# A change to a kernel

A Trainium2 kernel in Tile for eight cores. Each change is traced through the code before it is run; then its result is given, and at the end why.

## The inputs

From the reference program:

~~~python
kernel_name = 'mk_xattn_ffn_d1_seqx_r4_a539ad'
_drawn_inputs = setup_float32
def setup_float32(seed: int=0):
    np.random.seed(seed)
    _w = jnp.asarray
    def _rec_inputs():
        import jax
        import jax.numpy as jnp
        _rk = jax.random.key(0)
        x = 0.0003765 + 1 * jax.random.normal(jax.random.fold_in(_rk, 1), (8, 256, 512), jnp.float32)
        _lenS = 256 - jax.random.randint(jax.random.fold_in(_rk, 7), (8,), 0, max(1, 256 // 4) + 1, jnp.int32)
        _lenS2 = 256 - jax.random.randint(jax.random.fold_in(_rk, 8), (8,), 0, max(1, 256 // 4) + 1, jnp.int32)
        _ctx_2048P = jax.random.normal(jax.random.fold_in(_rk, 11), (8, 16, 512), jnp.float32)
        _ctx_2048c = jax.random.dirichlet(jax.random.fold_in(_rk, 511), 0.3 * jnp.ones((16,), jnp.float32), (8, 256))
        _ctx_2048t = jnp.einsum('bsk,bkd->bsd', _ctx_2048c, _ctx_2048P)
        _ctx_2048t = _ctx_2048t * jax.lax.rsqrt(jnp.mean(jnp.square(_ctx_2048t)) + 1e-12) * 0.953939
        ctx_2048 = -0.000292821 + 1.00034 * (_ctx_2048t + 0.3 * jax.random.normal(jax.random.fold_in(_rk, 611), (8, 256, 512), jnp.float32))
        return (x, ctx_2048)
    x, ctx_2048 = _rec_inputs()
    def _L0_xattn_setup():
        import jax, jax.numpy as jnp
        import numpy as np
        key = jax.random.key(0)
        k1, k2, k3, k4, k5 = jax.random.split(key, 5)
        B, D_MODEL, L = (2, 256, 512)
        HEAD_DIM = 8
        H = D_MODEL // HEAD_DIM
        return {'k': jax.random.normal(k1, (B, D_MODEL, L), dtype=jnp.float32), 'v': jax.random.normal(k2, (B, D_MODEL, L), dtype=jnp.float32), 'q': jax.random.normal(k3, (B, D_MODEL, L), dtype=jnp.float32), 'ssm_kernel': jax.random.normal(k4, (H, L), dtype=jnp.float32), 'D': jax.random.normal(k5, (H,), dtype=jnp.float32), 'head_dim': HEAD_DIM}
    _L0_xattn_all = _L0_xattn_setup()
    _L0_xattn_in = {k: v for k, v in _L0_xattn_all.items() if k in ('ssm_kernel', 'D')}
    del _L0_xattn_all
    def _L0_ffn_setup():
        import jax, jax.numpy as jnp
        import numpy as np
        HIDDEN = 512
        INTER = 2048
        BATCH, LOCAL_SEQ = (2, 1024)
        key = jax.random.key(0)
        k1, k2, k3 = jax.random.split(key, 3)
        h_shard = jax.random.normal(k1, (BATCH, LOCAL_SEQ, HIDDEN), dtype=jnp.float32)
        w_gate_up = jax.random.normal(k2, (2 * INTER, HIDDEN), dtype=jnp.float32) * 0.02
        w_down = jax.random.normal(k3, (HIDDEN, INTER), dtype=jnp.float32) * 0.02
        return {'h_shard': h_shard, 'w_gate_up': w_gate_up, 'w_down': w_down}
    _L0_ffn_all = _L0_ffn_setup()
    _L0_ffn_in = {k: v for k, v in _L0_ffn_all.items() if k in ('w_gate_up', 'w_down')}
    del _L0_ffn_all
    return {'x': x, 'ctx_2048': ctx_2048, 'L0_xattn_ssm_kernel': _L0_xattn_in['ssm_kernel'], 'L0_xattn_D': _L0_xattn_in['D'], 'L0_ffn_w_gate_up': _L0_ffn_in['w_gate_up'], 'L0_ffn_w_down': _L0_ffn_in['w_down']}
def setup_float32(seed=0):
    import zlib
    import numpy as np
    out = dict(_drawn_inputs(seed))
    spreads = {}
    factors = {'L0_ffn_w_gate_up': 8.0, 'L0_ffn_w_down': 8.0}
    for name, (base, spread) in spreads.items():
        noise = np.random.default_rng([zlib.crc32(name.encode()), seed]).standard_normal(out[name].shape)
        drawn = base * np.exp(spread * noise) if base else spread * noise
        out[name] = jnp.asarray(drawn.astype(out[name].dtype))
    for name, factor in factors.items():
        out[name] = (out[name] * factor).astype(out[name].dtype)
    return out
def setup_inputs():
    return {k: jnp.asarray(v).astype(jnp.bfloat16) for k, v in setup_float32(0).items()}
~~~

## The kernel

This version passes the check below.

~~~python
import concourse.bass as bass
from concourse import mybir
from concourse.masks import make_identity
BF16 = mybir.dt.bfloat16
F32 = mybir.dt.float32
ALU = mybir.AluOpType
ACTF = mybir.ActivationFunctionType
EPS = 1e-5
GROUPS = [list(range(8))]
def input_shard_spec():
    ax = ("core_a", "core_b", "hbm")
    return {
        "x": (None, ax, None),
        "ctx_2048": (None, ax, None),
        "L0_xattn_ssm_kernel": (ax, None),
        "L0_xattn_D": (ax,),
        "L0_ffn_w_gate_up": (ax, None),
        "L0_ffn_w_down": (None, ax),
    }
def raw(ap, offset, dims):
    return bass.AP(tensor=ap.tensor, offset=ap.offset + offset, ap=[list(ap.ap[0])] + dims)
def kernel(tc, ins, outs):
    nc = tc.nc
    out = outs[0]
    x = ins["x"][:, :, :].rearrange("(t b) q l -> t q b l", t=2)
    ctx = ins["ctx_2048"][:, :, :].rearrange("(t b) q l -> t q b l", t=2)
    sk, dd = ins["L0_xattn_ssm_kernel"], ins["L0_xattn_D"]
    wgu = ins["L0_ffn_w_gate_up"][:, :].rearrange("(c p) h -> c p h", p=128)
    wd = ins["L0_ffn_w_down"][:, :].rearrange("(c p) i -> p c i", p=128)
    E = mybir.EngineType
    with tc.manual_schedule(engines={E.PE, E.Activation, E.DVE, E.Pool, E.SP}), tc.sbuf_pool(name="sbuf", bufs=1) as sb, tc.psum_pool(name="psum", bufs=1) as ps, \
            tc.tile_pool(name="dram", bufs=1, space=bass.MemoryType.DRAM) as dr:
        def tile(name, shape, dt=BF16, **kw):
            return sb.tile(shape, dt, name=name, **kw)
        def bank(name, shape, dt, tag, bufs):
            return ps.tile(shape, dt, name=name, tag=tag, bufs=bufs)
        ident = tile("ident", [128, 128])
        ctx_sb = [tile(f"ctx{t}", [128, 512]) for t in range(2)]
        x_sb = [tile(f"x{t}", [128, 512]) for t in range(2)]
        wg_sb = [tile(f"wg{c}", [128, 512]) for c in range(4)]
        wd_sb = tile("wd_sb", [128, 4, 256])
        d_bc = tile("d_bc", [128, 4])
        zero = tile("zero", [128, 512])
        pad = dr.tile([4, 256], BF16, name="pad")
        toepA = tile("toepA", [128, 4, 384])
        toep0 = tile("toep0", [128, 4, 128])
        mhalf = tile("mhalf", [128, 1], F32)
        scr = tile("scr", [128, 1])
        z4 = tile("z4", [4, 128])
        nc.gpsimd.memset(z4[:], 0.0)
        nc.vector.memset(zero[:], 0.0)
        ska, pa = sk[:], pad[:]
        nc.sync.dma_start(out=ctx_sb[0][:], in_=ctx[0])
        nc.sync.dma_start(out=pad[:, 128:256], in_=sk[:, 0:128])
        nc.sync.dma_start(out=x_sb[0][:], in_=x[0])
        nc.sync.dma_start(out=wg_sb[0][:], in_=wgu[0])
        nc.sync.dma_start(out=toepA[:], in_=bass.AP(tensor=ska.tensor, offset=ska.offset + 1,
                                                    ap=[[1, 128], [512, 4], [1, 384]]))
        nc.gpsimd.dma_start(out=pad[:, 0:128], in_=z4[:])
        make_identity(nc, ident[:])
        nc.gpsimd.dma_start(out=d_bc[:], in_=bass.AP(tensor=dd[:].tensor, offset=dd[:].offset, ap=[[0, 128], [1, 4]]))
        nc.gpsimd.memset(mhalf[:], -0.5)
        nc.scalar.activation(scr[:], zero[:, 0:1], ACTF.Silu)
        nc.scalar.dma_start(out=toep0[:], in_=bass.AP(tensor=pa.tensor, offset=pa.offset + 1,
                                                      ap=[[1, 128], [256, 4], [1, 128]]))
        nc.sync.dma_start(out=wg_sb[1][:], in_=wgu[1])
        nc.sync.dma_start(out=ctx_sb[1][:], in_=ctx[1])
        for c in range(2, 4):
            nc.sync.dma_start(out=wg_sb[c][:], in_=wgu[c])
        nc.sync.dma_start(out=x_sb[1][:], in_=x[1])
        nc.sync.dma_start(out=wd_sb[:], in_=wd)
        wp = bank("wp", [128, 512], F32, "yp", 3)
        def warm(n, cols=512):
            for _ in range(n):
                nc.tensor.matmul(wp[:, 0:cols], zero[:, 0:128], zero[:, 0:cols], start=True, stop=True)
        wgT = [tile(f"wgT{c}", [128, 4, 128]) for c in range(4)]
        wdT = tile("wdT", [128, 2, 512])
        wgA = [tile(f"wgA{c}", [128, 8, 512]) for c in range(4)]
        wdA = tile("wdA", [128, 8, 1024])
        cols = [(0, 0, 512), (1, 0, 256), (1, 256, 256)]
        every = [tile(f"every{k}", [128, 8, n]) for k, (_, _, n) in enumerate(cols)]
        fin = [tile(f"fin{k}", [128, n]) for k, (_, _, n) in enumerate(cols)]
        k2 = [tile(f"k2_{t}", [128, 16, 64]) for t in range(2)]
        q2 = [tile(f"q2_{t}", [128, 16, 64]) for t in range(2)]
        kv = [tile(f"kv_{t}", [128, 16, 144]) for t in range(2)]
        x2 = [tile(f"x2_{t}", [128, 512], F32) for t in range(2)]
        xnT = [tile(f"xnT_{t}", [128, 4, 128]) for t in range(2)]
        hT = [tile(f"hT_{t}", [128, 16, 128]) for t in range(2)]
        with tc.collective(replica_groups=GROUPS, sems=8,
                           shared_outs=[a[:] for a in wgA] + [wdA[:]] + [e[:] for e in every]) as cc:
            def broadcast(k, dst, src):
                inc = cc.remote_dma_broadcast_einops(dst, src, remote_sem=cc.sems[k], repeat="R p f -> S p R f")
                cc.wait_inc(cc.sems[k], inc, acquire=[dst])
            def transpose4(src):
                pt = bank("pt", [128, 4, 128], BF16, "mix", 3)
                for b in range(4):
                    nc.tensor.transpose(pt[:, b, :], src(b), ident[:])
                return pt
            def rstd(stats, tag):
                mv = tile(f"mv{tag}", [128, 2], F32)
                ve = tile(f"ve{tag}", [128, 1], F32)
                rs = tile(f"rs{tag}", [128, 1], F32)
                nc.vector.bn_aggr(out=mv[:], in_=stats)
                nc.vector.tensor_scalar(out=ve[:], in0=mv[:, 1:2], scalar1=EPS, scalar2=None, op0=ALU.add)
                nc.gpsimd.tensor_tensor(out=rs[:], in0=ve[:], in1=mhalf[:], op=ALU.pow)
                return mv, rs
            V, A, G = nc.vector, nc.scalar, nc.gpsimd
            S = {}
            def k_rev(t, eng):
                S["cr", t] = tile(f"cr{t}", [128, 4, 128])
                eng.tensor_copy(out=S["cr", t][:], in_=raw(ctx_sb[t][:], 127, [[128, 4], [-1, 128]]))
            def k_tr(t):
                pt = transpose4(lambda b: S["cr", t][:, b, :])
                S["k", t] = pt[:].rearrange("p a (h e) -> p (a h) e", h=4)
            def k_main(t):
                V.tensor_copy(out=k2[t][:, :, 0:32], in_=S["k", t])
            def k_dup(t):
                A.copy(out=k2[t][:, :, 32:48], in_=S["k", t][:, :, 0:16])
            def k_sq(t):
                A.activation(kv[t][:, :, 0:32], k2[t][:, :, 0:32], ACTF.Square)
            def k_mul(t, d, eng):
                n = 32 if d < 4 else 16
                eng.tensor_mul(out=kv[t][:, :, d * 32:d * 32 + n], in0=k2[t][:, :, 0:n], in1=k2[t][:, :, d * 4:d * 4 + n])
            def q_stats(t):
                st = tile(f"sta{t}", [128, 6], F32)
                V.bn_stats(out=st[:], in_=x_sb[t][:])
                S["q", t] = rstd(st[:], f"a{t}")
            def q_norm(t):
                mv, rs = S["q", t]
                S["qn", t] = tile(f"qn{t}", [128, 512])
                V.tensor_scalar(out=S["qn", t][:], in0=x_sb[t][:], scalar1=mv[:, 0:1], scalar2=rs[:],
                                op0=ALU.subtract, op1=ALU.mult)
            def q_tr(t):
                pt = transpose4(lambda b: S["qn", t][:, b * 128:(b + 1) * 128])
                S["qt", t] = pt[:].rearrange("p a (h e) -> p (a h) e", h=4)
            def q_copy(t, half, copy):
                copy(out=q2[t][:, :, half * 32:half * 32 + 32], in_=S["qt", t])
            def w_tr(c):
                S["w", c] = transpose4(lambda b: wg_sb[c][:, b * 128:(b + 1) * 128])
            def w_send(c, copy):
                copy(out=wgT[c][:], in_=S["w", c][:])
                broadcast(c, wgA[c][:], wgT[c][:].rearrange("p a b -> p (a b)"))
            def wd_tr(i):
                S["wd", i] = transpose4(lambda b: wd_sb[:, b, i * 128:(i + 1) * 128])
            def wd_copy(i, copy):
                copy(out=wdT[:, i], in_=S["wd", i][:].rearrange("p a b -> p (a b)"))
            def wd_send():
                broadcast(4, wdA[:], wdT[:].rearrange("p a b -> p (a b)"))
            def toep_diag():
                dI = tile("dI", [128, 4, 128])
                d3 = raw(d_bc[:], 0, [[1, 4], [0, 128]])
                G.tensor_mul(out=dI[:], in0=raw(ident[:], 127, [[0, 4], [-1, 128]]), in1=d3)
                S["dI"] = dI
            def toep_add():
                V.tensor_add(out=toep0[:], in0=toep0[:], in1=S["dI"][:])
            def conv(t, lb, part):
                if part != 1:
                    S["yp", t, lb] = []
                for hp in range(2):
                    if part != 1:
                        S["yp", t, lb].append(bank("yp", [128, 2, 144], F32, "yp", 3))
                    yp = S["yp", t, lb][hp]
                    for hh in range(2):
                        h = hp * 2 + hh
                        for s in range(lb + 1):
                            if (s == lb and part == 0) or (s < lb and part == 1):
                                continue
                            w = toep0[:, h, :] if s == lb else toepA[:, h, (lb - s - 1) * 128:(lb - s) * 128]
                            nc.tensor.matmul(yp[:, hh, :], w, kv[t][:, s * 4 + h, :], start=(hh == 0 and s == 0), stop=(s == lb),
                                             skip_group_check=True)
            def evac(t, lb):
                ys = tile("ys", [128, 4, 4, 48], tag="ys", bufs=4)
                S["y", t, lb] = ys
                for hp in range(2):
                    yp = S["yp", t, lb][hp]
                    hs = slice(2 * hp, 2 * hp + 2)
                    v = yp[:, :, 0:128].rearrange("p h (d e) -> p h d e", d=4)
                    A.copy(out=ys[:, hs, :, 16:48], in_=v)
                    A.copy(out=ys[:, hs, 1:4, 4:16], in_=v[:, :, 1:4, 20:32])
            def prod4(t, lb):
                pr = tile("pr", [128, 8, 128], tag="pr", bufs=5)
                S["pr", t, lb] = pr
                q = q2[t][:, lb * 4:lb * 4 + 4, :]
                for hp in range(2):
                    V.tensor_mul(out=raw(pr[:], 512 + hp * 64, [[32, 2], [16, 2], [1, 16]]),
                                 in0=raw(q, hp * 128 + 16, [[64, 2], [16, 2], [1, 16]]),
                                 in1=raw(S["yp", t, lb][hp][:], 128, [[144, 2], [0, 2], [1, 16]]))
            def prod(t, lb):
                ys = S["y", t, lb]
                pr = S["pr", t, lb]
                q, y, p = q2[t][:, lb * 4:lb * 4 + 4, :], ys[:], pr[:]
                V.tensor_mul(out=raw(p, 0, [[128, 4], [32, 4], [1, 32]]),
                             in0=raw(q, 32, [[-4, 4], [64, 4], [1, 32]]),
                             in1=raw(y, 16, [[44, 4], [192, 4], [1, 32]]))
                V.tensor_mul(out=raw(p, 640, [[128, 3], [32, 4], [1, 32]]),
                             in0=raw(q, 4, [[4, 3], [64, 4], [1, 32]]),
                             in1=raw(y, 64, [[48, 3], [192, 4], [1, 32]]))
            def acc_x(t, half):
                S["acc", t, half] = bank("acc", [128, 256], F32, "acc", 2)
                nc.tensor.matmul(S["acc", t, half][:], ident[:], x_sb[t][:, half * 256:(half + 1) * 256],
                                 start=True, stop=False, skip_group_check=True)
            def red(t, lb):
                acc, col = S["acc", t, lb // 2], (lb % 2) * 128
                for m in range(8):
                    nc.tensor.matmul(acc[:, col:col + 128], S["pr", t, lb][:, m, :], ident[:], start=False,
                                     stop=(m == 7), skip_group_check=True)
            def n_stats(t, half):
                if ("st", t) not in S:
                    S["st", t] = tile(f"stb{t}", [128, 2, 6], F32)
                V.bn_stats(out=S["st", t][:, half, :], in_=S["acc", t, half][:])
            def n_rstd(t):
                S["n", t] = rstd(S["st", t][:], f"b{t}")
            def n_norm(t):
                mv, rs = S["n", t]
                nm = tile(f"nm{t}", [128, 1], F32)
                xn = tile(f"xn{t}", [128, 512])
                S["xn", t] = xn
                V.scalar_tensor_tensor(out=nm[:], in0=mv[:, 0:1], scalar=-1.0, in1=rs[:], op0=ALU.mult, op1=ALU.mult)
                A.activation(xn[:, 256:512], S["acc", t, 1][:], ACTF.Identity, bias=nm[:], scale=rs[:])
                V.tensor_scalar(out=xn[:, 0:256], in0=S["acc", t, 0][:], scalar1=mv[:, 0:1], scalar2=rs[:],
                                op0=ALU.subtract, op1=ALU.mult)
            def n_tr(t):
                pt = transpose4(lambda b: S["xn", t][:, b * 128:(b + 1) * 128])
                A.copy(out=xnT[t][:, 0:2], in_=pt[:, 0:2])
                V.tensor_copy(out=xnT[t][:, 2:4], in_=pt[:, 2:4])
            def n_keep(t):
                for half in range(2):
                    A.copy(out=x2[t][:, half * 256:(half + 1) * 256], in_=S["acc", t, half][:])
            def gate_up(t, g):
                c, gp = g // 2, g % 2
                gu = bank("gu", [128, 2, 2, 128], F32, "mix", 3)
                for u in range(2):
                    for j in range(2):
                        for hb in range(4):
                            nc.tensor.matmul(gu[:, u, j, :], wgA[c][:, 2 * gp + j + 4 * u, hb * 128:(hb + 1) * 128],
                                             xnT[t][:, hb, :], start=(hb == 0), stop=(hb == 3))
                sg = tile("sg", [128, 2, 128], tag="sg", bufs=3)
                A.activation(sg[:], gu[:, 0], ACTF.Silu)
                s = c * 4 + gp * 2
                V.tensor_mul(out=hT[t][:, s:s + 2, :], in0=sg[:], in1=gu[:, 1])
            def down(k):
                t, lo, n = cols[k]
                dn = bank("dn", [128, n], F32, "acc", 2)
                for s in range(16):
                    ib = (s % 4) * 4 + s // 4
                    o = (ib % 2) * 512 + lo
                    nc.tensor.matmul(dn[:], hT[t][:, s, :], wdA[:, ib // 2, o:o + n], start=(s == 0), stop=(s == 15))
                V.tensor_add(out=fin[k][:], in0=dn[:], in1=x2[t][:, lo:lo + n])
                broadcast(5 + k, every[k][:], fin[k][:])
                dst = out[t * 4:t * 4 + 4, :, lo:lo + n].rearrange("b (r q) l -> q b r l", r=8)
                nc.sync.dma_start(out=dst, in_=every[k][:])
            VC, AC, GC = V.tensor_copy, A.copy, G.tensor_copy
            warm(5)
            k_rev(0, V)
            k_tr(0)
            q_stats(0)
            toep_diag()
            k_main(0)
            k_dup(0)
            warm(4)
            k_mul(0, 4, G)
            k_sq(0)
            for d in (1, 2, 3):
                k_mul(0, d, V)
            w_tr(0)
            w_send(0, AC)
            conv(0, 3, 0)
            q_norm(0)
            w_tr(1)
            w_send(1, AC)
            q_tr(0)
            toep_add()
            conv(0, 3, 1)
            q_copy(0, 0, VC)
            q_copy(0, 1, VC)
            k_rev(1, G)
            w_tr(2)
            w_send(2, AC)
            k_tr(1)
            evac(0, 3)
            acc_x(0, 1)
            acc_x(0, 0)
            conv(0, 2, 2)
            k_main(1)
            prod4(0, 3)
            prod(0, 3)
            evac(0, 2)
            conv(0, 1, 2)
            k_dup(1)
            prod4(0, 2)
            prod(0, 2)
            evac(0, 1)
            red(0, 3)
            conv(0, 0, 2)
            prod4(0, 1)
            prod(0, 1)
            red(0, 2)
            evac(0, 0)
            n_stats(0, 1)
            k_mul(1, 4, G)
            w_tr(3)
            prod4(0, 0)
            k_sq(1)
            prod(0, 0)
            red(0, 1)
            q_stats(1)
            k_mul(1, 1, V)
            k_mul(1, 3, G)
            k_mul(1, 2, V)
            q_norm(1)
            q_tr(1)
            red(0, 0)
            n_stats(0, 0)
            n_rstd(0)
            w_send(3, AC)
            conv(1, 3, 2)
            q_copy(1, 0, VC)
            q_copy(1, 1, VC)
            n_norm(0)
            evac(1, 3)
            n_tr(0)
            prod4(1, 3)
            n_keep(0)
            conv(1, 2, 2)
            gate_up(0, 0)
            acc_x(1, 1)
            acc_x(1, 0)
            evac(1, 2)
            prod(1, 3)
            prod4(1, 2)
            conv(1, 1, 2)
            gate_up(0, 1)
            evac(1, 1)
            prod4(1, 1)
            prod(1, 2)
            conv(1, 0, 2)
            red(1, 3)
            wd_tr(0)
            wd_copy(0, AC)
            prod(1, 1)
            gate_up(0, 2)
            evac(1, 0)
            red(1, 2)
            n_stats(1, 1)
            wd_tr(1)
            wd_copy(1, AC)
            wd_send()
            prod4(1, 0)
            prod(1, 0)
            gate_up(0, 3)
            red(1, 1)
            red(1, 0)
            gate_up(0, 4)
            n_stats(1, 0)
            n_rstd(1)
            gate_up(0, 5)
            n_norm(1)
            gate_up(0, 6)
            n_tr(1)
            n_keep(1)
            gate_up(0, 7)
            for g in range(4):
                gate_up(1, g)
            down(0)
            for g in range(4, 8):
                gate_up(1, g)
            down(1)
            down(2)
~~~

## The check

Each version is built for the chip and then run in the instruction-level simulator with its race detector on. The run must end, and the outputs must be finite and agree with the reference within bounds. A version can fail by a data race, a semaphore race, a deadlock, NaN or inf, wrong values, a read of memory that it has not written, or a refusal by the build. The simulator fills memory that was never written with NaN and refuses most reads of bytes that still belong to an earlier tile. Tile gives a tile its slot at its first write; tiles of one tag take their slots in the order in which the code first writes them, while other ready work may be reordered; a deadlock over slots is found when the kernel is built. The race detector takes semaphore waits and drains, with what follows from them, as order. Queue order serves between TensorE's matmuls and transposes, except in the row-tile case below; on another engine it does not order a compute instruction's write after an earlier compute instruction's read, whatever the distance. It also counts as data races, when nothing orders them, two engines on one PSUM bank and 32-partition quadrant, reads included; two matmuls from different row tiles of one tiling mode into one bank and quadrant; and two Pool instructions in which different Q7 cores both read or both write the same 16 partitions, the cores being counted from each operand's start partition. A wait on an engine's compute instruction covers its earlier compute instructions. Most reads of SBUF or PSUM bytes last written under another tensor's name are refused, padding included.

## Change 1, to the kernel above

~~~diff
--- before.py
+++ after.py
@@ -6,6 +6,7 @@
 ALU = mybir.AluOpType
 ACTF = mybir.ActivationFunctionType
 EPS = 1e-5
+MIX, YP = 3, 3
 GROUPS = [list(range(8))]
 def input_shard_spec():
     ax = ("core_a", "core_b", "hbm")
@@ -52,24 +53,24 @@
         ska, pa = sk[:], pad[:]
         nc.sync.dma_start(out=ctx_sb[0][:], in_=ctx[0])
         nc.sync.dma_start(out=pad[:, 128:256], in_=sk[:, 0:128])
-        nc.sync.dma_start(out=x_sb[0][:], in_=x[0])
-        nc.sync.dma_start(out=wg_sb[0][:], in_=wgu[0])
+        nc.sync.dma_start(out=d_bc[:], in_=bass.AP(tensor=dd[:].tensor, offset=dd[:].offset, ap=[[0, 128], [1, 4]]))
         nc.sync.dma_start(out=toepA[:], in_=bass.AP(tensor=ska.tensor, offset=ska.offset + 1,
                                                     ap=[[1, 128], [512, 4], [1, 384]]))
+        nc.sync.dma_start(out=x_sb[0][:], in_=x[0])
         nc.gpsimd.dma_start(out=pad[:, 0:128], in_=z4[:])
         make_identity(nc, ident[:])
-        nc.gpsimd.dma_start(out=d_bc[:], in_=bass.AP(tensor=dd[:].tensor, offset=dd[:].offset, ap=[[0, 128], [1, 4]]))
         nc.gpsimd.memset(mhalf[:], -0.5)
         nc.scalar.activation(scr[:], zero[:, 0:1], ACTF.Silu)
         nc.scalar.dma_start(out=toep0[:], in_=bass.AP(tensor=pa.tensor, offset=pa.offset + 1,
                                                       ap=[[1, 128], [256, 4], [1, 128]]))
-        nc.sync.dma_start(out=wg_sb[1][:], in_=wgu[1])
         nc.sync.dma_start(out=ctx_sb[1][:], in_=ctx[1])
+        for c in range(2):
+            nc.sync.dma_start(out=wg_sb[c][:], in_=wgu[c])
+        nc.sync.dma_start(out=x_sb[1][:], in_=x[1])
         for c in range(2, 4):
             nc.sync.dma_start(out=wg_sb[c][:], in_=wgu[c])
-        nc.sync.dma_start(out=x_sb[1][:], in_=x[1])
         nc.sync.dma_start(out=wd_sb[:], in_=wd)
-        wp = bank("wp", [128, 512], F32, "yp", 3)
+        wp = bank("wp", [128, 512], F32, "yp", YP)
         def warm(n, cols=512):
             for _ in range(n):
                 nc.tensor.matmul(wp[:, 0:cols], zero[:, 0:128], zero[:, 0:cols], start=True, stop=True)
@@ -91,278 +92,414 @@
             def broadcast(k, dst, src):
                 inc = cc.remote_dma_broadcast_einops(dst, src, remote_sem=cc.sems[k], repeat="R p f -> S p R f")
                 cc.wait_inc(cc.sems[k], inc, acquire=[dst])
-            def transpose4(src):
-                pt = bank("pt", [128, 4, 128], BF16, "mix", 3)
-                for b in range(4):
+            def transpose(src, n=4):
+                pt = bank("pt", [128, n, 128], BF16, "mix", MIX)
+                for b in range(n):
                     nc.tensor.transpose(pt[:, b, :], src(b), ident[:])
                 return pt
-            def rstd(stats, tag):
-                mv = tile(f"mv{tag}", [128, 2], F32)
-                ve = tile(f"ve{tag}", [128, 1], F32)
-                rs = tile(f"rs{tag}", [128, 1], F32)
-                nc.vector.bn_aggr(out=mv[:], in_=stats)
-                nc.vector.tensor_scalar(out=ve[:], in0=mv[:, 1:2], scalar1=EPS, scalar2=None, op0=ALU.add)
-                nc.gpsimd.tensor_tensor(out=rs[:], in0=ve[:], in1=mhalf[:], op=ALU.pow)
-                return mv, rs
             V, A, G = nc.vector, nc.scalar, nc.gpsimd
+            VC, AC, GC = V.tensor_copy, A.copy, G.tensor_copy
             S = {}
             def k_rev(t, eng):
                 S["cr", t] = tile(f"cr{t}", [128, 4, 128])
                 eng.tensor_copy(out=S["cr", t][:], in_=raw(ctx_sb[t][:], 127, [[128, 4], [-1, 128]]))
             def k_tr(t):
-                pt = transpose4(lambda b: S["cr", t][:, b, :])
+                pt = transpose(lambda b: S["cr", t][:, b, :])
                 S["k", t] = pt[:].rearrange("p a (h e) -> p (a h) e", h=4)
             def k_main(t):
                 V.tensor_copy(out=k2[t][:, :, 0:32], in_=S["k", t])
             def k_dup(t):
-                A.copy(out=k2[t][:, :, 32:48], in_=S["k", t][:, :, 0:16])
+                V.tensor_copy(out=k2[t][:, :, 32:48], in_=S["k", t][:, :, 0:16])
             def k_sq(t):
                 A.activation(kv[t][:, :, 0:32], k2[t][:, :, 0:32], ACTF.Square)
             def k_mul(t, d, eng):
                 n = 32 if d < 4 else 16
                 eng.tensor_mul(out=kv[t][:, :, d * 32:d * 32 + n], in0=k2[t][:, :, 0:n], in1=k2[t][:, :, d * 4:d * 4 + n])
+            def aggr(name, t, stats):
+                S[name, t] = tile(f"mv{name}{t}", [128, 2], F32)
+                V.bn_aggr(out=S[name, t][:], in_=stats)
+            def add_eps(name, t):
+                S[name + "v", t] = tile(f"ve{name}{t}", [128, 1], F32)
+                V.tensor_scalar(out=S[name + "v", t][:], in0=S[name, t][:, 1:2], scalar1=EPS, scalar2=None, op0=ALU.add)
+            def rsqrt(name, t):
+                S[name + "r", t] = tile(f"rs{name}{t}", [128, 1], F32)
+                G.tensor_tensor(out=S[name + "r", t][:], in0=S[name + "v", t][:], in1=mhalf[:], op=ALU.pow)
             def q_stats(t):
-                st = tile(f"sta{t}", [128, 6], F32)
-                V.bn_stats(out=st[:], in_=x_sb[t][:])
-                S["q", t] = rstd(st[:], f"a{t}")
+                S["qs", t] = tile(f"sta{t}", [128, 6], F32)
+                V.bn_stats(out=S["qs", t][:], in_=x_sb[t][:])
+            def q_aggr(t):
+                aggr("q", t, S["qs", t][:])
+            def q_eps(t):
+                add_eps("q", t)
+            def q_pow(t):
+                rsqrt("q", t)
             def q_norm(t):
-                mv, rs = S["q", t]
                 S["qn", t] = tile(f"qn{t}", [128, 512])
-                V.tensor_scalar(out=S["qn", t][:], in0=x_sb[t][:], scalar1=mv[:, 0:1], scalar2=rs[:],
+                V.tensor_scalar(out=S["qn", t][:], in0=x_sb[t][:], scalar1=S["q", t][:, 0:1], scalar2=S["qr", t][:],
                                 op0=ALU.subtract, op1=ALU.mult)
             def q_tr(t):
-                pt = transpose4(lambda b: S["qn", t][:, b * 128:(b + 1) * 128])
+                pt = transpose(lambda b: S["qn", t][:, b * 128:(b + 1) * 128])
                 S["qt", t] = pt[:].rearrange("p a (h e) -> p (a h) e", h=4)
             def q_copy(t, half, copy):
                 copy(out=q2[t][:, :, half * 32:half * 32 + 32], in_=S["qt", t])
             def w_tr(c):
-                S["w", c] = transpose4(lambda b: wg_sb[c][:, b * 128:(b + 1) * 128])
-            def w_send(c, copy):
+                S["w", c] = transpose(lambda b: wg_sb[c][:, b * 128:(b + 1) * 128])
+            def w_copy(c, copy):
                 copy(out=wgT[c][:], in_=S["w", c][:])
+            def w_send(c):
                 broadcast(c, wgA[c][:], wgT[c][:].rearrange("p a b -> p (a b)"))
             def wd_tr(i):
-                S["wd", i] = transpose4(lambda b: wd_sb[:, b, i * 128:(i + 1) * 128])
+                S["wd", i] = transpose(lambda b: wd_sb[:, b, i * 128:(i + 1) * 128])
             def wd_copy(i, copy):
                 copy(out=wdT[:, i], in_=S["wd", i][:].rearrange("p a b -> p (a b)"))
             def wd_send():
                 broadcast(4, wdA[:], wdT[:].rearrange("p a b -> p (a b)"))
             def toep_diag():
-                dI = tile("dI", [128, 4, 128])
-                d3 = raw(d_bc[:], 0, [[1, 4], [0, 128]])
-                G.tensor_mul(out=dI[:], in0=raw(ident[:], 127, [[0, 4], [-1, 128]]), in1=d3)
-                S["dI"] = dI
+                S["dI"] = tile("dI", [128, 4, 128])
+                G.tensor_mul(out=S["dI"][:], in0=raw(ident[:], 127, [[0, 4], [-1, 128]]),
+                             in1=raw(d_bc[:], 0, [[1, 4], [0, 128]]))
             def toep_add():
                 V.tensor_add(out=toep0[:], in0=toep0[:], in1=S["dI"][:])
-            def conv(t, lb, part):
+            def conv(t, lb, hp, part):
                 if part != 1:
-                    S["yp", t, lb] = []
-                for hp in range(2):
-                    if part != 1:
-                        S["yp", t, lb].append(bank("yp", [128, 2, 144], F32, "yp", 3))
-                    yp = S["yp", t, lb][hp]
-                    for hh in range(2):
-                        h = hp * 2 + hh
-                        for s in range(lb + 1):
-                            if (s == lb and part == 0) or (s < lb and part == 1):
-                                continue
-                            w = toep0[:, h, :] if s == lb else toepA[:, h, (lb - s - 1) * 128:(lb - s) * 128]
-                            nc.tensor.matmul(yp[:, hh, :], w, kv[t][:, s * 4 + h, :], start=(hh == 0 and s == 0), stop=(s == lb),
-                                             skip_group_check=True)
-            def evac(t, lb):
-                ys = tile("ys", [128, 4, 4, 48], tag="ys", bufs=4)
-                S["y", t, lb] = ys
-                for hp in range(2):
-                    yp = S["yp", t, lb][hp]
-                    hs = slice(2 * hp, 2 * hp + 2)
-                    v = yp[:, :, 0:128].rearrange("p h (d e) -> p h d e", d=4)
-                    A.copy(out=ys[:, hs, :, 16:48], in_=v)
-                    A.copy(out=ys[:, hs, 1:4, 4:16], in_=v[:, :, 1:4, 20:32])
-            def prod4(t, lb):
-                pr = tile("pr", [128, 8, 128], tag="pr", bufs=5)
-                S["pr", t, lb] = pr
-                q = q2[t][:, lb * 4:lb * 4 + 4, :]
-                for hp in range(2):
-                    V.tensor_mul(out=raw(pr[:], 512 + hp * 64, [[32, 2], [16, 2], [1, 16]]),
-                                 in0=raw(q, hp * 128 + 16, [[64, 2], [16, 2], [1, 16]]),
-                                 in1=raw(S["yp", t, lb][hp][:], 128, [[144, 2], [0, 2], [1, 16]]))
-            def prod(t, lb):
-                ys = S["y", t, lb]
+                    S["yp", t, lb, hp] = bank("yp", [128, 2, 144], F32, "yp", YP)
+                yp = S["yp", t, lb, hp]
+                for hh in range(2):
+                    h = hp * 2 + hh
+                    for s in range(lb + 1):
+                        if (s == lb and part == 0) or (s < lb and part == 1):
+                            continue
+                        w = toep0[:, h, :] if s == lb else toepA[:, h, (lb - s - 1) * 128:(lb - s) * 128]
+                        nc.tensor.matmul(yp[:, hh, :], w, kv[t][:, s * 4 + h, :], start=(hh == 0 and s == 0),
+                                         stop=(s == lb), skip_group_check=True)
+            def evac(t, lb, hp, copy):
+                if hp == 0:
+                    S["ys", t, lb] = tile("ys", [128, 4, 4, 48], tag="ys", bufs=5)
+                    S["y4", t, lb] = tile("y4", [128, 4, 16], tag="y4", bufs=5)
+                ys, y4, yp = S["ys", t, lb], S["y4", t, lb], S["yp", t, lb, hp]
+                hs = slice(2 * hp, 2 * hp + 2)
+                v = yp[:, :, 0:128].rearrange("p h (d e) -> p h d e", d=4)
+                copy(out=ys[:, hs, :, 16:48], in_=v)
+                copy(out=ys[:, hs, 1:4, 4:16], in_=v[:, :, 1:4, 20:32])
+                copy(out=y4[:, hs, :], in_=yp[:, :, 128:144])
+            def terms(t, lb):
+                if ("pr", t, lb) not in S:
+                    S["pr", t, lb] = tile("pr", [128, 8, 128], tag="pr", bufs=5)
+                return S["pr", t, lb][:], q2[t][:, lb * 4:lb * 4 + 4, :]
+            def prod(t, lb, side):
+                (p, q), y = terms(t, lb), S["ys", t, lb][:]
+                if side == 0:
+                    V.tensor_mul(out=raw(p, 0, [[128, 4], [32, 4], [1, 32]]),
+                                 in0=raw(q, 32, [[-4, 4], [64, 4], [1, 32]]),
+                                 in1=raw(y, 16, [[44, 4], [192, 4], [1, 32]]))
+                else:
+                    V.tensor_mul(out=raw(p, 640, [[128, 3], [32, 4], [1, 32]]),
+                                 in0=raw(q, 4, [[4, 3], [64, 4], [1, 32]]),
+                                 in1=raw(y, 64, [[48, 3], [192, 4], [1, 32]]))
+            def prod4(t, lb, eng):
+                p, q = terms(t, lb)
+                eng.tensor_mul(out=raw(p, 512, [[32, 4], [16, 2], [1, 16]]),
+                               in0=raw(q, 16, [[64, 4], [16, 2], [1, 16]]),
+                               in1=raw(S["y4", t, lb][:], 0, [[16, 4], [0, 2], [1, 16]]))
+            def padd(t, lb, eng):
+                S["sum", t, lb] = tile("psum4", [128, 4, 128], tag="psum4", bufs=4)
                 pr = S["pr", t, lb]
-                q, y, p = q2[t][:, lb * 4:lb * 4 + 4, :], ys[:], pr[:]
-                V.tensor_mul(out=raw(p, 0, [[128, 4], [32, 4], [1, 32]]),
-                             in0=raw(q, 32, [[-4, 4], [64, 4], [1, 32]]),
-                             in1=raw(y, 16, [[44, 4], [192, 4], [1, 32]]))
-                V.tensor_mul(out=raw(p, 640, [[128, 3], [32, 4], [1, 32]]),
-                             in0=raw(q, 4, [[4, 3], [64, 4], [1, 32]]),
-                             in1=raw(y, 64, [[48, 3], [192, 4], [1, 32]]))
+                eng.tensor_add(out=S["sum", t, lb][:], in0=pr[:, 0:4, :], in1=pr[:, 4:8, :])
             def acc_x(t, half):
                 S["acc", t, half] = bank("acc", [128, 256], F32, "acc", 2)
                 nc.tensor.matmul(S["acc", t, half][:], ident[:], x_sb[t][:, half * 256:(half + 1) * 256],
                                  start=True, stop=False, skip_group_check=True)
             def red(t, lb):
                 acc, col = S["acc", t, lb // 2], (lb % 2) * 128
-                for m in range(8):
-                    nc.tensor.matmul(acc[:, col:col + 128], S["pr", t, lb][:, m, :], ident[:], start=False,
-                                     stop=(m == 7), skip_group_check=True)
+                src, n = (S["sum", t, lb], 4) if ("sum", t, lb) in S else (S["pr", t, lb], 8)
+                for m in range(n):
+                    nc.tensor.matmul(acc[:, col:col + 128], src[:, m, :], ident[:], start=False,
+                                     stop=(m == n - 1), skip_group_check=True)
             def n_stats(t, half):
-                if ("st", t) not in S:
-                    S["st", t] = tile(f"stb{t}", [128, 2, 6], F32)
-                V.bn_stats(out=S["st", t][:, half, :], in_=S["acc", t, half][:])
-            def n_rstd(t):
-                S["n", t] = rstd(S["st", t][:], f"b{t}")
-            def n_norm(t):
-                mv, rs = S["n", t]
-                nm = tile(f"nm{t}", [128, 1], F32)
-                xn = tile(f"xn{t}", [128, 512])
-                S["xn", t] = xn
-                V.scalar_tensor_tensor(out=nm[:], in0=mv[:, 0:1], scalar=-1.0, in1=rs[:], op0=ALU.mult, op1=ALU.mult)
-                A.activation(xn[:, 256:512], S["acc", t, 1][:], ACTF.Identity, bias=nm[:], scale=rs[:])
-                V.tensor_scalar(out=xn[:, 0:256], in0=S["acc", t, 0][:], scalar1=mv[:, 0:1], scalar2=rs[:],
-                                op0=ALU.subtract, op1=ALU.mult)
-            def n_tr(t):
-                pt = transpose4(lambda b: S["xn", t][:, b * 128:(b + 1) * 128])
-                A.copy(out=xnT[t][:, 0:2], in_=pt[:, 0:2])
-                V.tensor_copy(out=xnT[t][:, 2:4], in_=pt[:, 2:4])
-            def n_keep(t):
-                for half in range(2):
-                    A.copy(out=x2[t][:, half * 256:(half + 1) * 256], in_=S["acc", t, half][:])
+                if ("ns", t) not in S:
+                    S["ns", t] = tile(f"stb{t}", [128, 2, 6], F32)
+                V.bn_stats(out=S["ns", t][:, half, :], in_=S["acc", t, half][:])
+            def n_aggr(t):
+                aggr("n", t, S["ns", t][:])
+            def n_eps(t):
+                add_eps("n", t)
+            def n_pow(t):
+                rsqrt("n", t)
+            def n_nm(t):
+                S["nm", t] = tile(f"nm{t}", [128, 1], F32)
+                V.scalar_tensor_tensor(out=S["nm", t][:], in0=S["n", t][:, 0:1], scalar=-1.0, in1=S["nr", t][:],
+                                       op0=ALU.mult, op1=ALU.mult)
+            def n_norm(t, half):
+                if ("xn", t) not in S:
+                    S["xn", t] = tile(f"xn{t}", [128, 512])
+                dst, acc, rs = S["xn", t][:, half * 256:(half + 1) * 256], S["acc", t, half], S["nr", t]
+                if half:
+                    A.activation(dst, acc[:], ACTF.Identity, bias=S["nm", t][:], scale=rs[:])
+                else:
+                    V.tensor_scalar(out=dst, in0=acc[:], scalar1=S["n", t][:, 0:1], scalar2=rs[:],
+                                    op0=ALU.subtract, op1=ALU.mult)
+            def n_tr(t, half):
+                S["nt", t, half] = transpose(lambda b: S["xn", t][:, half * 256 + b * 128:half * 256 + (b + 1) * 128], 2)
+            def xn_copy(t, half, copy):
+                copy(out=xnT[t][:, 2 * half:2 * half + 2], in_=S["nt", t, half][:])
+            def n_keep(t, half):
+                A.copy(out=x2[t][:, half * 256:(half + 1) * 256], in_=S["acc", t, half][:])
             def gate_up(t, g):
                 c, gp = g // 2, g % 2
-                gu = bank("gu", [128, 2, 2, 128], F32, "mix", 3)
+                gu = S["gu", t, g] = bank("gu", [128, 2, 2, 128], F32, "mix", MIX)
                 for u in range(2):
                     for j in range(2):
                         for hb in range(4):
                             nc.tensor.matmul(gu[:, u, j, :], wgA[c][:, 2 * gp + j + 4 * u, hb * 128:(hb + 1) * 128],
                                              xnT[t][:, hb, :], start=(hb == 0), stop=(hb == 3))
-                sg = tile("sg", [128, 2, 128], tag="sg", bufs=3)
-                A.activation(sg[:], gu[:, 0], ACTF.Silu)
-                s = c * 4 + gp * 2
-                V.tensor_mul(out=hT[t][:, s:s + 2, :], in0=sg[:], in1=gu[:, 1])
+            def g_silu(t, g):
+                S["sg", t, g] = tile("sg", [128, 2, 128], tag="sg", bufs=3)
+                A.activation(S["sg", t, g][:], S["gu", t, g][:, 0], ACTF.Silu)
+            def g_mul(t, g):
+                V.tensor_mul(out=hT[t][:, 2 * g:2 * g + 2, :], in0=S["sg", t, g][:], in1=S["gu", t, g][:, 1])
             def down(k):
                 t, lo, n = cols[k]
-                dn = bank("dn", [128, n], F32, "acc", 2)
+                dn = S["dn", k] = bank("dn", [128, n], F32, "acc", 2)
                 for s in range(16):
                     ib = (s % 4) * 4 + s // 4
                     o = (ib % 2) * 512 + lo
                     nc.tensor.matmul(dn[:], hT[t][:, s, :], wdA[:, ib // 2, o:o + n], start=(s == 0), stop=(s == 15))
-                V.tensor_add(out=fin[k][:], in0=dn[:], in1=x2[t][:, lo:lo + n])
+            def fin_add(k):
+                t, lo, n = cols[k]
+                V.tensor_add(out=fin[k][:], in0=S["dn", k][:], in1=x2[t][:, lo:lo + n])
+            def fin_send(k):
+                t, lo, n = cols[k]
                 broadcast(5 + k, every[k][:], fin[k][:])
                 dst = out[t * 4:t * 4 + 4, :, lo:lo + n].rearrange("b (r q) l -> q b r l", r=8)
                 nc.sync.dma_start(out=dst, in_=every[k][:])
-            VC, AC, GC = V.tensor_copy, A.copy, G.tensor_copy
-            warm(5)
+            warm(1, 256)
+            warm(1, 256)
+            warm(1, 256)
+            warm(1, 256)
+            warm(1, 256)
+            warm(1, 256)
+            warm(1, 256)
+            warm(1, 256)
+            warm(1, 256)
+            warm(1, 256)
             k_rev(0, V)
+            warm(1, 256)
+            toep_diag()
+            warm(1, 256)
             k_tr(0)
-            q_stats(0)
-            toep_diag()
+            warm(1, 256)
             k_main(0)
+            warm(1, 256)
+            warm(1, 256)
+            warm(1, 256)
             k_dup(0)
-            warm(4)
             k_mul(0, 4, G)
             k_sq(0)
-            for d in (1, 2, 3):
-                k_mul(0, d, V)
-            w_tr(0)
-            w_send(0, AC)
-            conv(0, 3, 0)
-            q_norm(0)
-            w_tr(1)
-            w_send(1, AC)
-            q_tr(0)
-            toep_add()
-            conv(0, 3, 1)
-            q_copy(0, 0, VC)
-            q_copy(0, 1, VC)
-            k_rev(1, G)
-            w_tr(2)
-            w_send(2, AC)
-            k_tr(1)
-            evac(0, 3)
+            warm(1, 256)
+            k_mul(0, 1, V)
+            warm(1, 256)
+            warm(1, 256)
+            k_mul(0, 2, V)
             acc_x(0, 1)
             acc_x(0, 0)
-            conv(0, 2, 2)
+            k_mul(0, 3, V)
+            q_stats(0)
+            conv(0, 3, 0, 0)
+            k_rev(1, G)
+            conv(0, 3, 1, 0)
+            toep_add()
+            q_aggr(0)
+            w_tr(0)
+            q_eps(0)
+            w_tr(1)
+            q_pow(0)
+            q_stats(1)
+            w_copy(0, AC)
+            conv(0, 2, 0, 2)
+            w_copy(1, AC)
+            conv(0, 3, 0, 1)
+            q_norm(0)
+            w_send(0)
+            conv(0, 3, 1, 1)
+            w_tr(2)
+            q_aggr(1)
+            evac(0, 3, 0, AC)
+            q_eps(1)
+            q_tr(0)
+            k_tr(1)
+            evac(0, 3, 1, AC)
+            q_copy(0, 0, VC)
+            q_pow(1)
+            conv(0, 2, 1, 2)
             k_main(1)
-            prod4(0, 3)
-            prod(0, 3)
-            evac(0, 2)
-            conv(0, 1, 2)
+            evac(0, 2, 0, AC)
+            conv(0, 1, 0, 2)
+            w_send(1)
+            q_copy(0, 1, VC)
+            k_mul(1, 4, G)
+            evac(0, 2, 1, AC)
+            conv(0, 1, 1, 2)
             k_dup(1)
-            prod4(0, 2)
-            prod(0, 2)
-            evac(0, 1)
+            prod(0, 3, 0)
+            w_tr(3)
+            evac(0, 1, 0, AC)
+            prod(0, 2, 0)
+            conv(0, 0, 0, 2)
+            wd_tr(0)
+            evac(0, 1, 1, AC)
+            prod(0, 3, 1)
+            conv(0, 0, 1, 2)
+            prod(0, 2, 1)
+            evac(0, 0, 0, AC)
+            prod(0, 1, 0)
+            evac(0, 0, 1, AC)
+            prod(0, 1, 1)
+            prod4(0, 3, V)
+            prod4(0, 2, V)
+            w_copy(2, AC)
             red(0, 3)
-            conv(0, 0, 2)
-            prod4(0, 1)
-            prod(0, 1)
+            prod4(0, 1, V)
+            prod(0, 0, 0)
+            w_copy(3, AC)
+            prod(0, 0, 1)
+            w_send(2)
             red(0, 2)
-            evac(0, 0)
+            prod4(0, 0, V)
+            k_sq(1)
+            k_mul(1, 1, V)
+            w_send(3)
+            red(0, 1)
             n_stats(0, 1)
-            k_mul(1, 4, G)
-            w_tr(3)
-            prod4(0, 0)
-            k_sq(1)
-            prod(0, 0)
-            red(0, 1)
-            q_stats(1)
-            k_mul(1, 1, V)
-            k_mul(1, 3, G)
+            wd_copy(0, AC)
+            red(0, 0)
             k_mul(1, 2, V)
+            k_mul(1, 3, V)
+            wd_tr(1)
             q_norm(1)
+            conv(1, 3, 0, 2)
+            wd_copy(1, AC)
+            n_stats(0, 0)
             q_tr(1)
-            red(0, 0)
-            n_stats(0, 0)
-            n_rstd(0)
-            w_send(3, AC)
-            conv(1, 3, 2)
+            n_aggr(0)
+            wd_send()
+            evac(1, 3, 0, AC)
+            n_eps(0)
+            conv(1, 3, 1, 2)
+            n_pow(0)
             q_copy(1, 0, VC)
+            conv(1, 2, 0, 2)
             q_copy(1, 1, VC)
-            n_norm(0)
-            evac(1, 3)
-            n_tr(0)
-            prod4(1, 3)
-            n_keep(0)
-            conv(1, 2, 2)
+            evac(1, 3, 1, AC)
+            n_nm(0)
+            conv(1, 2, 1, 2)
+            n_norm(0, 0)
+            n_norm(0, 1)
+            conv(1, 1, 0, 2)
+            prod(1, 3, 0)
+            evac(1, 2, 0, AC)
+            n_tr(0, 0)
+            prod(1, 3, 1)
+            n_tr(0, 1)
+            prod4(1, 3, V)
+            evac(1, 2, 1, AC)
+            xn_copy(0, 0, VC)
+            conv(1, 1, 1, 2)
+            padd(1, 3, V)
+            xn_copy(0, 1, AC)
+            conv(1, 0, 0, 2)
+            prod(1, 2, 0)
+            evac(1, 1, 0, AC)
             gate_up(0, 0)
+            prod(1, 2, 1)
+            evac(1, 1, 1, AC)
+            prod4(1, 2, V)
+            padd(1, 2, V)
+            evac(1, 0, 0, AC)
+            prod(1, 1, 0)
+            conv(1, 0, 1, 2)
+            gate_up(0, 1)
+            n_keep(0, 0)
+            prod(1, 1, 1)
+            evac(1, 0, 1, AC)
+            prod4(1, 1, V)
+            padd(1, 1, V)
+            g_silu(0, 0)
+            prod(1, 0, 0)
+            n_keep(0, 1)
+            gate_up(0, 2)
+            g_silu(0, 1)
+            prod(1, 0, 1)
+            prod4(1, 0, V)
+            g_mul(0, 0)
+            padd(1, 0, V)
             acc_x(1, 1)
             acc_x(1, 0)
-            evac(1, 2)
-            prod(1, 3)
-            prod4(1, 2)
-            conv(1, 1, 2)
-            gate_up(0, 1)
-            evac(1, 1)
-            prod4(1, 1)
-            prod(1, 2)
-            conv(1, 0, 2)
+            g_silu(0, 2)
             red(1, 3)
-            wd_tr(0)
-            wd_copy(0, AC)
-            prod(1, 1)
-            gate_up(0, 2)
-            evac(1, 0)
+            g_mul(0, 1)
             red(1, 2)
+            g_mul(0, 2)
+            red(1, 1)
             n_stats(1, 1)
-            wd_tr(1)
-            wd_copy(1, AC)
-            wd_send()
-            prod4(1, 0)
-            prod(1, 0)
+            red(1, 0)
             gate_up(0, 3)
-            red(1, 1)
-            red(1, 0)
+            n_stats(1, 0)
+            n_aggr(1)
+            n_eps(1)
             gate_up(0, 4)
-            n_stats(1, 0)
-            n_rstd(1)
+            n_pow(1)
+            g_silu(0, 3)
+            g_mul(0, 3)
+            n_nm(1)
+            n_norm(1, 0)
             gate_up(0, 5)
-            n_norm(1)
+            n_norm(1, 1)
+            g_silu(0, 4)
+            n_keep(1, 0)
+            g_mul(0, 4)
+            n_tr(1, 1)
+            n_keep(1, 1)
+            g_silu(0, 5)
+            n_tr(1, 0)
+            xn_copy(1, 1, AC)
+            g_mul(0, 5)
             gate_up(0, 6)
-            n_tr(1)
-            n_keep(1)
+            xn_copy(1, 0, VC)
+            gate_up(1, 0)
+            g_silu(0, 6)
+            g_mul(0, 6)
+            gate_up(1, 1)
+            g_silu(1, 0)
+            g_mul(1, 0)
             gate_up(0, 7)
-            for g in range(4):
-                gate_up(1, g)
+            g_silu(1, 1)
+            g_mul(1, 1)
             down(0)
-            for g in range(4, 8):
-                gate_up(1, g)
+            g_silu(0, 7)
+            g_mul(0, 7)
+            gate_up(1, 2)
+            fin_add(0)
+            fin_send(0)
+            gate_up(1, 3)
+            g_silu(1, 2)
+            g_mul(1, 2)
+            gate_up(1, 4)
+            g_silu(1, 3)
+            g_mul(1, 3)
+            gate_up(1, 5)
+            g_silu(1, 4)
+            g_mul(1, 4)
+            gate_up(1, 6)
+            g_silu(1, 5)
+            g_mul(1, 5)
+            gate_up(1, 7)
+            g_silu(1, 6)
+            g_mul(1, 6)
+            down(2)
+            g_silu(1, 7)
+            g_mul(1, 7)
             down(1)
-            down(2)
+            fin_add(2)
+            fin_send(2)
+            fin_add(1)
+            fin_send(1)
~~~

### Trace

1. The hunks, in the diff's order:
   - Constants: `MIX, YP = 3, 3` replace literal counts.
   - Loads: `d_bc` moves from the Pool queue to the SP queue, and the `x`, `ctx` and `wg` loads are reordered.
   - Helpers: `transpose4` becomes `transpose(src, n)`. `rstd` splits into aggr, eps and pow. `conv` takes one `hp` and `evac` copies a new `y4`. `prod4` reads `y4` from SBUF, and `padd` writes a new tag `psum4`.
   - Feed-forward: `gate_up` splits into `gate_up`, `g_silu`, `g_mul`. `down` splits into `down`, `fin_add`, `fin_send`.
   - Call list: rewritten. It touches PSUM tags mix, yp, acc, SBUF tags pr, ys, y4, sg, psum4, and the remote semaphores 0 to 7.

2. Loads. Is `d_bc` filled before its read? `nc.sync.dma_start(out=d_bc[:]...` is traced before `toep_diag()`, so a DMA-to-Pool wait is generated. `pad` still gets columns 0:128 from `z4` and 128:256 from `sk`, both before the `toep0` load on the scalar queue. This closes.

3. PSUM space. mix 3, yp 3 and acc 2 make 8 banks, the whole of PSUM. `pt` with n=2 and `yp` at 2×144×4 = 1152 bytes each stay within one 2 KiB bank. No bank is added.

4. Tag yp. Can a first write wait on something behind it?
   - Order of tiles: wp, (0,3,0), (0,3,1), (0,2,0), (0,2,1), (0,1,0), (0,1,1), (0,0,0), (0,0,1), (1,3,0) and so on.
   - (0,2,0) takes wp's bank, and the last `warm` is earlier.
   - (0,2,1) needs `evac(0, 3, 0, AC)`, which stands before it. Its matmuls, `conv(0, 3, 0, 1)`, are also earlier on PE.
   - (0,1,0) needs `evac(0, 3, 1, AC)`, and (0,1,1) needs `evac(0, 2, 0, AC)`. Both stand earlier.
   - In the second half, (1,1,0) needs `evac(1, 3, 0, AC)` and (1,0,1) needs `evac(1, 1, 0, AC)`. Both stand earlier.
   - `y4` takes over the old PSUM read by `prod4`, so evac is the only reader. No cycle.

5. Tag mix.
   - Order: k_tr0, w_tr0, w_tr1, w_tr2, q_tr0, k_tr1, w_tr3, wd_tr0, wd_tr1, q_tr1.
   - At `w_tr(3)`, w_tr2 is still unread because `w_copy(2, AC)` comes later. The other two banks have had their readers: `q_copy(0, 1, VC)` and `k_dup(1)` stand before it.
   - Is w_tr2's bank forced on it? Slots come from a free pool, so a bank already released serves. A strict rotation would make PE wait for `w_copy(2, AC)`, which sits behind `evac(0, 0, 0, AC)`, which needs a later `conv` on PE: a cycle. Nothing printed says that the slots rotate.
   - `wd_tr(0)` takes the remaining free bank. `wd_tr(1)` follows `w_copy(2)` and `w_copy(3)` in the list.
   - Later, gu(0,3) follows `g_mul(0, 0)`, and `n_tr(1, 0)` follows `g_mul(0, 4)`. gu(0,6) follows `g_mul(0, 5)` and `xn_copy(1, 1, AC)`.

6. Tag acc. `acc_x(1, 1)` and `acc_x(1, 0)` come after both `n_keep(0, ·)`. `down(0)` comes after both `n_keep(1, ·)`, `down(2)` takes the other bank, and `down(1)` follows `fin_add(0)`. Each accumulator has a bank to itself: `acc_x` starts it over 256 columns, and `red` adds with start=False. The Trainium skill's PSUM page says a matmul without `first_mm` adds where the bit is set, and it is set there. This closes.

7. Products. Are all of `ys`, `y4`, `pr` written before their reads?
   - Side 0 reads `ys` at 16+44d for 32 columns: block 0 columns 16:48, block 1 columns 12:44, block 3 columns 4:36. evac writes 16:48 in every block and 4:16 in blocks 1 to 3, so this is covered.
   - Side 1 reads 64+48d, which is columns 16:48 of blocks 1 to 3.
   - `prod4` writes 512 + 32h + 16j, four heads and two halves: all 128 columns of block 4.
   - `red(0, 3)`, `red(0, 2)`, `red(0, 1)`, `red(0, 0)` each follow both `prod` sides and `prod4` of their block. For t=1, `padd` follows all three and `red` reads four sums. This closes.

8. Second-attention order. `conv(1, 3, 0, 2)` follows `k_sq(1)` and `k_mul(1, 1..4)`. `n_nm(0)` precedes `n_norm(0, 1)`. `gate_up(1, 0)` follows both `xn_copy(1, ·)`. This closes.

9. hT. `g_mul(t, g)` writes `hT[t][:, 2 * g:2 * g + 2, :]`. The old index c*4 + gp*2 equals 2g, so the mapping holds: g=0 writes 0:2, g=3 writes 6:8, g=7 writes 14:16. `down(k)` loops `for s in range(16)` over `hT[t][:, s, :]`: the first trip reads slice 0, a middle trip slice 8, the last two slices 14 and 15. Are all sixteen slices written before `down(0)`? The list reads:

   `gate_up(0, 7)`, `g_silu(1, 1)`, `g_mul(1, 1)`, `down(0)`, `g_silu(0, 7)`, `g_mul(0, 7)`.

   The only writer of slices 14 and 15 of `hT[0]` is `g_mul(0, 7)`, traced after the reads. Dependencies come from each tile's access history as the instructions are traced. The two matmuls with s=14 and 15 therefore find no earlier writer and get no wait on it. `g_mul(0, 7)` gets a wait on those matmuls instead, as a write after a read.

10. Does anything else fill those bytes? `hT_0` is a tile of its own name in a bufs=1 pool, written only by `g_mul`. Its slot was taken at `g_mul(0, 0)`, so the tile exists and its last 2×128 bf16 elements per partition are unwritten. No earlier tile's name is on them. The write-after-read wait orders the pair, so it is no race. Nor is it a hang: the PE matmuls do not wait on `g_mul(0, 7)`, and ACT and DVE run on after them.

11. What the reads bring: never-written memory is NaN in the simulator. hT is the stationary operand, so at s=14 NaN weights enter every sum. `dn` becomes NaN, `fin_add(0)` carries it to `fin[0]`, and the broadcast takes it into `out` for columns 0:512 of the first four batches.

12. The same in the second half: `down(2)` precedes `g_silu(1, 7)` and `g_mul(1, 7)`, so slices 14 and 15 of `hT[1]` are unwritten there too. `down(1)` follows and is whole.

13. Weighing. Space, slots, the accumulator bits and the split products close. The certain fault is `down(0)` standing before `g_mul(0, 7)`, repeated at `down(2)`. It holds on every schedule, since program order fixes the dependency's direction. The unwritten bytes lie inside a live tile, so no refusal over an earlier tile's bytes applies; the read yields NaN, which spreads to PSUM and the output. The forecast is NaN on the way, with a report of the unwritten read itself as the nearest alternative.

Verdict before the run: it produces NaN or inf (chance of passing: 3 in 100).

### Result

The version read memory that it had not written, or went out of bounds.

~~~text
concourse.bass_interp.WorkerFailure: Worker process crashed during simulation: 1 (exit code 1), 3 (exit code 1), 5 (exit code 1), 7 (exit code 1)
Worker 1 raised RuntimeError: Attempt to read data for sbuf tensor hT_0_171 (id: 49) accessed memory that's uninitialized
(The other workers' errors are in this exception's `raised`, and on stderr.)
~~~

## Trying a fix

Steps 9 and 12 found it. `hT_0_171` is `hT[0]`, whose slices 14 and 15 `down(0)` reads before `g_mul(0, 7)` writes them. `down(2)` has the same slip before `g_mul(1, 7)`. Each call must follow its last product; the printed excerpt omits the other workers' errors.

~~~diff
--- before.py
+++ after.py
@@ -475,7 +475,7 @@
             g_silu(1, 1)
             g_mul(1, 1)
-            down(0)
             g_silu(0, 7)
             g_mul(0, 7)
+            down(0)
             gate_up(1, 2)
             fin_add(0)
@@ -496,7 +496,7 @@
             g_silu(1, 6)
             g_mul(1, 6)
-            down(2)
             g_silu(1, 7)
             g_mul(1, 7)
+            down(2)
             down(1)
             fin_add(2)
~~~

All sixteen slices are now written in program order before each `down` reads them, so the matmuls wait on `g_mul`. No tile is added, and the first-write order within mix, acc and sg is unchanged. `g_silu(0, 7)` and `g_silu(1, 7)` need only earlier `gate_up` calls, so no cycle appears. The remaining risk is a fault after the first stop, or rounding from the bf16 sums in `padd`; both look small. Chance of passing: 90 in 100.

The patched version passed the check.

The pass confirms that moving both `down` calls cures the refused read; it does not test either move alone, and the patched version was not run on a chip. No engine's own queue order changes. The patch gives up no part of the change and adds only the waits that the data need. The forecast's "need only earlier `gate_up` calls" is false: with three `sg` slots, `g_silu(0, 7)` also needs `g_mul(0, 6)`, which stands earlier.

## Why change 1 failed

A slice needs its writer before its reader in program order, because Tile derives a wait only from accesses already traced. The rule comes from the code's order and the refusal. In the passing kernel `gate_up` did its own `V.tensor_mul` into `hT`, and all eight calls stood before `down(0)`. A chip would be harmed too: by the code, two of sixteen slices would be whatever lay in SBUF (not run).

The trace in hindsight. The forecast was not right about the outcome: it named NaN, but the run refused the read. The cause it found, in steps 9 and 10, is the true one.

Step 11, "NaN weights enter every sum", and step 13, "the read yields NaN", are false: the simulator stopped at the read itself. Step 13's own "nearest alternative" was the result.

Step 4, "(1,1,0) needs `evac(1, 3, 0, AC)`", is false. The three tiles just before (1,2,1) are (1,3,0), (1,3,1) and (1,2,0), so it is (1,2,1) that needs that evac; (1,1,0) needs `evac(1, 3, 1, AC)`, which also stands earlier, so the closing holds.

Step 5 rested on an unprinted slot rule; the patched version's build settles that no cycle exists there. Step 12's second fault is gone in that version.

To carry over. When a fused helper is split into separately placed calls, list for every reader of a tile the call that writes each slice it reads, first and last, and check that it precedes the reader in program order. Where the bytes are not yet written at the read, expect the simulator in most cases to refuse the read rather than to pass NaN on.
